# A change to a kernel

A Trainium2 kernel in Tile. Each change is traced through the code before it is run; then its result is given, and at the end why.

## The inputs

The reference program's inputs, by name, type and shape:

~~~text
L0_attn_x: float32 [1, 2048, 256]
L0_attn_W_qkv: float32 [256, 768]
L0_attn_W_o: float32 [256, 256]
L0_ffn_w_gate_up: float32 [2048, 256]
L0_ffn_w_proj: float32 [256, 1024]
L1_attn_Wq: float32 [256, 256]
L1_attn_bq: float32 [256]
L1_attn_Wk: float32 [256, 256]
L1_attn_bk: float32 [256]
L1_attn_Wv: float32 [256, 256]
L1_attn_bv: float32 [256]
L1_attn_Wo: float32 [256, 256]
L1_attn_bo: float32 [256]
L1_ffn_w_gate: float32 [256, 1024]
L1_ffn_w_up: float32 [256, 1024]
L1_ffn_w_down: float32 [1024, 256]
~~~

## The kernel

This version passes the check below. Parts that the changes do not touch are left out, as marked.

~~~python
# ... lines 1 to 3 stand in the diff
import concourse.bass as bass
import concourse.tile as tile
from concourse import mybir
from concourse._compat import with_exitstack
from concourse.masks import make_identity
F32 = mybir.dt.float32
BF16 = mybir.dt.bfloat16
AF = mybir.ActivationFunctionType
ALU = mybir.AluOpType
AX = mybir.AxisListType
PSUM = bass.MemoryType.PSUM
P = 128
S = 2048
E = 256
DC = E // P
H = 16
D = E // H
SLOT = 32
G = 4
F = 1024
FC = F // P
CH = 512
NCH = S // CH
T = CH // P
MASK = -1.0e30
RB = D
RM = D + 1
@with_exitstack
def macaron_kernel(ctx: ExitStack, tc: tile.TileContext, a, out):
    nc = tc.nc
    cpool = ctx.enter_context(tc.tile_pool(name="const", bufs=1))
    wpool = ctx.enter_context(tc.tile_pool(name="weights", bufs=1))
    xpool = ctx.enter_context(tc.tile_pool(name="x", bufs=1))
    ps2 = ctx.enter_context(tc.tile_pool(name="ps2", bufs=2, space=PSUM))
    ps3 = ctx.enter_context(tc.tile_pool(name="ps3", bufs=3, space=PSUM))
    ps1 = ctx.enter_context(tc.tile_pool(name="ps1", bufs=1, space=PSUM))
    def ps_pair(name):
        return ps2.tile([P, 2, CH], F32, tag="pair", name=name)
    def ps_one(name):
# ... lines 43 to 98 stand in the diff
        nc.scalar.activation(aw, wb, AF.Abs)
        sg = qp.tile([P, 512], BF16, tag="sg", name=f"sg{i}")
# ... lines 101 to 106 stand in the diff
        nc.vector.scalar_tensor_tensor(big, sc, 257.0 / 512.0, aw, ALU.mult, ALU.is_lt)
        q = qp.tile([P, 512], BF16, tag="q", name=f"q{i}")
        nc.vector.tensor_tensor(q, big, sg, ALU.mult)
        wh = qp.tile([P, 512], BF16, tag="wh", name=f"wh{i}")
        nc.vector.tensor_tensor(wh, q, sc, ALU.mult)
        df = qp.tile([P, 512], BF16, tag="df", name=f"df{i}")
        nc.vector.tensor_tensor(df, wh, wb, ALU.subtract)
# ... lines 114 to 185 stand in the diff
            for dc in range(DC):
                nc.tensor.matmul(
                    pg[:, half, :],
                    lhsT=wgu[:, dc, half * F + f * P : half * F + (f + 1) * P],
                    rhs=xn[:, dc, :],
                    start=dc == 0,
                    stop=dc == DC - 1,
                )
        return pg
    def down(h, w, dc, name):
        po = ps_one(f"po_{name}_{dc}")
        for f in range(FC):
            nc.tensor.matmul(
                po,
                lhsT=w[:, f, dc * P : (dc + 1) * P],
                rhs=h[:, f, :],
                start=f == 0,
# ... lines 203 to 286 stand in the diff
            va = [
                kv.tile([P, T, H * VW + SLOT - VW], F32, tag=f"va{c}", name=f"va{layer}_{c}")
                for c in range(NCH)
            ]
            qtok = [
# ... lines 292 to 308 stand in the diff
                nc.gpsimd.memset(qt[:, :, :, RM : RM + 1], 0.0)
                if layer == 0:
                    for t in range(T):
                        nc.gpsimd.tensor_copy(qt[:, t, :, RB], slope4)
                for t in range(T):
                    tt = c * T + t
                    kt = ktok[tt % 2]
                    def project(lo, hi):
                        pp = ps_one(f"pp{layer}_{tt}_{lo}")[:, 0 : hi - lo]
                        for dc in range(DC):
                            nc.tensor.matmul(
                                pp,
                                lhsT=xn[:, dc, t * P : (t + 1) * P],
                                rhs=wqkv[:, dc, lo:hi],
                                start=dc == 0,
                                stop=layer == 0 and dc == DC - 1,
                            )
                        if layer == 1:
                            nc.tensor.matmul(
                                pp,
                                lhsT=ones_m[0:1, :],
                                rhs=b_qkv[:, lo:hi],
# ... lines 331 to 334 left out
                    qk = project(0, 2 * E).rearrange("p (h d) -> p h d", d=D)
                    if layer == 0:
# ... lines 337 to 341 left out
                    else:
# ... lines 343 to 349 left out
                        turned = ap.tile([P, 2 * H, D], F32, tag="rs", bufs=1, name=f"rs{tt}")
# ... lines 351 to 364 left out
                    pv = project(2 * E, 3 * E)
                    nc.scalar.copy(
                        va[c][:, t, 0 : H * VW].rearrange("p (h d) -> p h d", d=VW)[:, :, 0:D],
                        pv.rearrange("p (h d) -> p h d", d=D),
                    )
                    yield
                    pt = ps_one(f"ptk{layer}_{tt}").rearrange("p (g s) -> p g s", g=G)
                    for g in range(G):
# ... lines 373 to 377 left out
                    nc.scalar.copy(kT[c][:, :, t * P : (t + 1) * P], pt)
                    yield
                    pt = ps_one(f"ptq{layer}_{tt}").rearrange("p (g s) -> p g s", g=G)
                    for g in range(G):
# ... lines 382 to 385 left out
                        )
                    nc.scalar.copy(qT[:, :, t * P : (t + 1) * P], pt)
                    yield
            mxs = {}
            def mx_unit(n, t, kc, slots):
                c, g = divmod(n, G)
                if n not in mxs:
# ... lines 393 to 398 stand in the diff
                    nc.tensor.matmul(
                        pq,
                        lhsT=qTs[c][r0 : r0 + SLOT, g, t * P : (t + 1) * P],
                        rhs=kT[kc][r0 : r0 + SLOT, g, 0:w],
                        start=True,
                        stop=True,
                    )
                    to = mx[:, t, hh, kc : kc + 1]
                    if kc < c:
                        nc.vector.tensor_reduce(to, pq, AX.X, ALU.max)
                    else:
                        junk = ap.tile(
                            [P, CH], BF16, tag="junk", bufs=1, name=f"jk{layer}_{n}_{t}_{hh}"
                        )
                        nc.vector.tensor_tensor_reduce(
                            out=junk[:, 0:w],
                            in0=pq,
                            in1=mask_w[:, CH - w : CH],
                            scale=1.0,
                            scalar=MASK,
                            op0=ALU.add,
                            op1=ALU.max,
                            accum_out=to,
                        )
            def mx_end(n):
                c, g = divmod(n, G)
# ... lines 425 to 430 left out
                if layer == 0:
                    nc.gpsimd.tensor_tensor(
                        qt[:, :, hs, RM],
                        neg,
                        base4[:, c, hs].unsqueeze(1).to_broadcast([P, T, 4]),
                        ALU.add,
# ... lines 437 to 440 left out
            def mx_turn(n):
                c, g = divmod(n, G)
                pt = ps_one(f"ptm{layer}_{n}")
                for t in range(T):
# ... lines 445 to 449 left out
                qM = ap.tile([P, CH], F32, tag="qM", bufs=3, name=f"qM{layer}_{n}")
                nc.scalar.copy(qM, pt)
                qMs[n] = qM
            def st_pair(n, kb, hp):
                c, g = divmod(n, G)
                kc, t = divmod(kb, T)
                lo = t * P if kc == c else 0
                ps = ps_pair(f"pst{layer}_{n}_{kb}_{hp}")
                for i in range(2):
                    r0 = (2 * hp + i) * SLOT
                    nc.tensor.matmul(
                        ps[:, i, lo:CH],
# ... lines 462 to 480 stand in the diff
                    for i in range(2):
                        h = 4 * g + 2 * hp + i
                        nc.scalar.activation(
                            pT[:, i, lo:CH],
                            ps[:, i, lo:CH],
                            AF.Exp,
                            bias=alibi[:, h, off : off + 1],
                            scale=0.25,
# ... lines 489 to 535 stand in the diff
                else:
# ... lines 537 to 542 stand in the diff
            mx_cum = []
            for n in range(NG):
                c = n // G
                mx_list += [(n, t, kc) for t in range(T) for kc in range(c + 1)]
                mx_cum.append(len(mx_list))
            at_list = []
            at_cum = []
            for n in range(NG):
                at_cum.append(len(at_list))
                at_list += [(n, kb) for kb in range((n // G + 1) * T)]
            knots = [max(a - LEAD, -1) + 1e-6 * n for n, a in enumerate(at_cum)]
            def target(i):
                if i >= knots[-1]:
                    return mx_cum[-1]
                return int(np.interp(i, knots, mx_cum))
            later = []
            now = [0]
            def at(steps, fn, *args):
                later.append((now[0] + steps, fn, args))
            def run_due(all_of=False):
                while True:
                    due = [x for x in later if all_of or x[0] <= now[0]]
                    if not due:
                        return
# ... lines 567 to 666 stand in the diff
    rel = (p + P * (off - (NCH - 1) * T) - CH // 2).astype(f32)
# ... lines 668 to 682 stand in the diff
        "jcol": np.ascontiguousarray(np.arange(S, dtype=f32).reshape(S // P, P).T),
# ... lines 684 to 693 stand in the diff
    from concourse import mybir as _mybir
    from concourse.bass_utils import run_bass_kernel_spmd as _run
    v = {k: np.asarray(x) for k, x in inputs.items()}
    def grouped(w):
        return w.reshape(FC // 4, P, 4, -1).transpose(0, 2, 1, 3).reshape(F, -1)
    arrays = {
        "xT": v["L0_attn_x"][0].T,
# ... lines 701 to 707 stand in the diff
        "w_d1": grouped(v["L1_ffn_w_down"]),
        "w_qkv1": np.concatenate(
# ... lines 710 to 716 stand in the diff
    arrays = {f"in_{k}": np.ascontiguousarray(x) for k, x in arrays.items()}
    nc = _bacc.Bacc("TRN2", target_bir_lowering=False, num_devices=1)
    args = {
        k[3:]: nc.dram_tensor(k, x.shape, _mybir.dt.from_np(x.dtype), kind="ExternalInput").ap()
        for k, x in arrays.items()
    }
    out = nc.dram_tensor("out_dram", (E, S), F32, kind="ExternalOutput").ap()
# ... lines 724 to 726 left out
    return np.ascontiguousarray(r.results[0]["out_dram"].T)[None]
~~~

## The check

Each version is built for the chip and then run in the instruction-level simulator with its race detector on. The run must end, and the outputs must be finite and agree with the reference within bounds. A version can fail by a data race, a semaphore race, a deadlock, NaN or inf, wrong values, a read of memory that it has not written, or a refusal by the build. The simulator fills memory that was never written with NaN and refuses most reads of bytes that still belong to an earlier tile. Tile gives a tile its slot at its first write; tiles of one tag take their slots in the order in which the code first writes them, while other ready work may be reordered; a deadlock over slots is found when the kernel is built.

## Change 1, to the kernel above

~~~diff
--- before.py
+++ after.py
@@ -1,3 +1,4 @@
+from collections import deque
 from contextlib import ExitStack
 import ml_dtypes
 import numpy as np
@@ -43,56 +44,73 @@
         return ps3.tile([P, CH], F32, tag="one", name=name)
     def ps_acc(name):
         return ps1.tile([P, CH], F32, tag="acc", name=name)
-    xs = []
-    for c in range(NCH):
-        x = xpool.tile([P, DC, CH], F32, tag=f"x{c}", name=f"x{c}")
-        nc.sync.dma_start(
-            out=x, in_=a["xT"][:, c * CH : (c + 1) * CH].rearrange("(dc p) s -> p dc s", p=P)
+    ctx.enter_context(
+        tc.manual_schedule(
+            engines={
+                mybir.EngineType.PE,
+                mybir.EngineType.Activation,
+                mybir.EngineType.DVE,
+                mybir.EngineType.Pool,
+            }
         )
-        xs.append(x)
+    )
+    xs = [xpool.tile([P, DC, CH], F32, tag=f"x{c}", name=f"x{c}") for c in range(NCH)]
+    xns = [xpool.tile([P, DC, CH], F32, tag=f"xn{c}", name=f"xn{c}") for c in range(NCH)]
+    def load_x(c, engine):
+        engine.dma_start(
+            out=xs[c], in_=a["xT"][:, c * CH : (c + 1) * CH].rearrange("(dc p) s -> p dc s", p=P)
+        )
     ident = cpool.tile([P, P], F32, name="ident")
     make_identity(nc, ident)
-    mask_w = cpool.tile([P, CH], F32, name="mask_w")
+    mask_w = cpool.tile([P, CH], BF16, name="mask_w")
     nc.gpsimd.memset(mask_w, 0.0)
     nc.gpsimd.affine_select(
         out=mask_w[:, CH - P : CH], in_=mask_w[:, CH - P : CH], compare_op=ALU.is_ge, fill=MASK,
         base=0, pattern=[[-1, P]], channel_multiplier=1,
     )
+    half_m = cpool.tile([P, P], BF16, name="half_m")
+    nc.vector.memset(half_m, 0.0)
+    nc.vector.memset(half_m[0:64, 0:64], 1.0)
+    nc.vector.memset(half_m[64:128, 64:128], 1.0)
     mean_m = cpool.tile([P, P], F32, name="mean_m")
     nc.vector.memset(mean_m, 1.0 / E)
     ones_m = cpool.tile([P, P], F32, name="ones_m")
     nc.vector.memset(ones_m, 1.0)
-    half_m = cpool.tile([P, P], BF16, name="half_m")
-    nc.vector.memset(half_m, 0.0)
-    nc.vector.memset(half_m[0:64, 0:64], 1.0)
-    nc.vector.memset(half_m[64:128, 64:128], 1.0)
     eps_ln = cpool.tile([P, 1], F32, name="eps_ln")
     nc.vector.memset(eps_ln, 1e-5)
     eps_rms = cpool.tile([P, 1], F32, name="eps_rms")
-    nc.vector.memset(eps_rms, float(np.finfo(np.float32).eps))
-    den_m = cpool.tile([P, P], F32, name="den_m")
-    nc.sync.dma_start(out=den_m, in_=a["den_m"])
-    key_of = cpool.tile([P, P // SLOT, P], BF16, name="key_of")
-    nc.sync.dma_start(out=key_of, in_=a["key_of"])
-    after = cpool.tile([P, P // SLOT, P], BF16, name="after")
-    nc.sync.dma_start(out=after, in_=a["after"])
-    slope4 = cpool.tile([P, H], F32, name="slope4")
-    nc.sync.dma_start(out=slope4, in_=a["slope4"])
-    base4 = cpool.tile([P, NCH, H], F32, name="base4")
-    nc.sync.dma_start(out=base4, in_=a["base4"])
-    alibi = cpool.tile([P, H, T * NCH], F32, name="alibi")
-    nc.sync.dma_start(out=alibi, in_=a["alibi"])
-    jcol = cpool.tile([P, S // P], F32, name="jcol")
-    nc.sync.dma_start(out=jcol, in_=a["jcol"])
-    cos_t = cpool.tile([P, S // P, D], F32, name="cos_t")
-    nc.sync.dma_start(out=cos_t, in_=a["cos"])
-    sin_t = cpool.tile([P, S // P, D], F32, name="sin_t")
-    nc.sync.dma_start(out=sin_t, in_=a["sin"])
+    nc.vector.memset(eps_rms, 4 * float(np.finfo(np.float32).eps))
+    lpool = ctx.enter_context(tc.tile_pool(name="ln", bufs=1))
     ffn0_scope = ExitStack()
     w0pool = ffn0_scope.enter_context(tc.tile_pool(name="weights0", bufs=1, side="right"))
     wgu0 = w0pool.tile([P, DC, 2 * F], F32, name="wgu0")
     wp0 = w0pool.tile([P, FC, E], F32, name="wp0")
-    def quantize(raw, dst, qp, i):
+    slope4 = w0pool.tile([P, H], F32, name="slope4")
+    base4 = w0pool.tile([P, NCH, H], F32, name="base4")
+    alibi = w0pool.tile([P, H, T * NCH], F32, name="alibi")
+    jcol = w0pool.tile([P, S // P], F32, name="jcol")
+    block_of = w0pool.tile([P, P], BF16, name="block_of")
+    later_block = w0pool.tile([P, P], BF16, name="later_block")
+    raw_scope = ExitStack()
+    rp = raw_scope.enter_context(tc.tile_pool(name="quant_raw", bufs=6))
+    qp = raw_scope.enter_context(tc.tile_pool(name="quant", bufs=3))
+    def quantize(i):
+        if i < 4 * DC:
+            n, dc = (0, 2, 1, 3)[i // DC], i % DC
+            raw = rp.tile([P, 512], F32, tag="raw", name=f"raw{i}")
+            nc.sync.dma_start(
+                out=raw, in_=a["w_gu0"][dc * P : (dc + 1) * P, n * 512 : (n + 1) * 512]
+            )
+            dst = wgu0[:, dc, n * 512 : (n + 1) * 512]
+        else:
+            n = i - 4 * DC
+            raw = rp.tile([P, 2, E], F32, tag="raw", name=f"raw{i}")
+            nc.sync.dma_start(
+                out=raw,
+                in_=a["w_p0"][n * 2 * P : (n + 1) * 2 * P, :].rearrange("(fc p) d -> p fc d", p=P),
+            )
+            raw = raw.rearrange("p f d -> p (f d)")
+            dst = wp0[:, 2 * n : 2 * n + 2, :].rearrange("p f d -> p (f d)")
         wb = qp.tile([P, 512], BF16, tag="wb", name=f"wb{i}")
         nc.vector.tensor_copy(wb, raw)
         aw = qp.tile([P, 512], BF16, tag="aw", name=f"aw{i}")
@@ -101,6 +119,7 @@
         nc.scalar.activation(sg, wb, AF.Sign)
         ps = ps_one(f"psq{i}")
         nc.tensor.matmul(ps, lhsT=half_m, rhs=aw, start=True, stop=True)
+        yield
         sc = qp.tile([P, 512], BF16, tag="sc", name=f"sc{i}")
         nc.vector.tensor_scalar(sc, ps, 1.0 / 64.0, 1e-8, ALU.mult, ALU.max)
         big = qp.tile([P, 512], BF16, tag="big", name=f"big{i}")
@@ -114,72 +133,49 @@
         wq = qp.tile([P, 512], BF16, tag="wq", name=f"wq{i}")
         nc.vector.tensor_tensor(wq, wb, df, ALU.add)
         nc.scalar.copy(dst, wq)
-    with tc.tile_pool(name="quant_raw", bufs=4) as rp, tc.tile_pool(name="quant", bufs=2) as qp:
-        i = 0
-        for n in range(2 * F // 512):
-            for dc in range(DC):
-                raw = rp.tile([P, 512], F32, tag="raw", name=f"rawg{dc}{n}")
-                nc.sync.dma_start(
-                    out=raw, in_=a["w_gu0"][dc * P : (dc + 1) * P, n * 512 : (n + 1) * 512]
-                )
-                quantize(raw, wgu0[:, dc, n * 512 : (n + 1) * 512], qp, i)
-                i += 1
-        for n in range(FC // 2):
-            raw = rp.tile([P, 2, E], F32, tag="raw", name=f"rawp{n}")
-            nc.sync.dma_start(
-                out=raw,
-                in_=a["w_p0"][n * 2 * P : (n + 1) * 2 * P, :].rearrange("(fc p) d -> p fc d", p=P),
-            )
-            quantize(
-                raw.rearrange("p f d -> p (f d)"),
-                wp0[:, 2 * n : 2 * n + 2, :].rearrange("p f d -> p (f d)"),
-                qp,
-                i,
-            )
-            i += 1
+        yield
     def load_attn(layer):
         wqkv = wpool.tile([P, DC, 3 * E], F32, tag="wqkv", name=f"wqkv{layer}")
-        nc.scalar.dma_start(
-            out=wqkv, in_=a[f"w_qkv{layer}"].rearrange("(dc p) f -> p dc f", p=P)
-        )
-        wo = wpool.tile([P, G, E], F32, tag="wo", name=f"wo{layer}")
-        nc.scalar.dma_start(out=wo, in_=a[f"w_o{layer}"].rearrange("(g p) d -> p g d", p=P))
+        nc.sync.dma_start(out=wqkv, in_=a[f"w_qkv{layer}"].rearrange("(dc p) f -> p dc f", p=P))
+        wo = wpool.tile([P, G // 2, E], F32, tag="wo", name=f"wo{layer}")
+        nc.sync.dma_start(out=wo, in_=a[f"w_o{layer}"].rearrange("(q p) d -> p q d", p=P))
         return wqkv, wo
-    attn_w = {0: load_attn(0)}
-    b_qkv = wpool.tile([1, 3 * E], F32, name="b_qkv")
-    nc.gpsimd.dma_start(out=b_qkv, in_=a["b_qkv1"])
-    b_o = wpool.tile([P, DC], F32, name="b_o")
-    nc.gpsimd.dma_start(out=b_o, in_=a["b_o1"])
-    def layernorm_pieces(c, lp, name, bufs=1):
-        x = xs[c]
-        pm = ps_one(f"pm_{name}")
-        for dc in range(DC):
-            nc.tensor.matmul(pm, lhsT=mean_m, rhs=x[:, dc, :], start=dc == 0, stop=dc == DC - 1)
-        xc = lp.tile([P, DC, CH], F32, tag="xc", bufs=bufs, name=f"xc_{name}")
-        nc.vector.tensor_tensor(
-            xc, x, pm.unsqueeze(1).to_broadcast([P, DC, CH]), ALU.subtract
-        )
-        xn = lp.tile([P, DC, CH], F32, tag="xn", bufs=bufs, name=f"xn_{name}")
-        nc.scalar.activation(xn, xc, AF.Square)
-        yield
-        pv = ps_one(f"pv_{name}")
-        for dc in range(DC):
-            nc.tensor.matmul(pv, lhsT=mean_m, rhs=xn[:, dc, :], start=dc == 0, stop=dc == DC - 1)
-        sd = lp.tile([P, CH], F32, tag="sd", bufs=bufs, name=f"sd_{name}")
-        nc.scalar.activation(sd, pv, AF.Sqrt, bias=eps_ln)
-        nc.vector.reciprocal(sd, sd)
-        nc.vector.tensor_tensor(
-            xn, xc, sd.unsqueeze(1).to_broadcast([P, DC, CH]), ALU.mult
-        )
-        yield
-        return xn
-    def layernorm(c, lp, name):
-        pieces = layernorm_pieces(c, lp, name, bufs=2)
-        while True:
-            try:
-                next(pieces)
-            except StopIteration as end:
-                return end.value
+    background = deque()
+    held = deque()
+    pending = [0] * NCH
+    def pull():
+        if background and next(background[0], "end") == "end":
+            background.popleft()
+    def ready(c):
+        while pending[c]:
+            pull()
+    def layernorm(c, name):
+        pending[c] += 1
+        def pieces():
+            x, xn = xs[c], xns[c]
+            s = lpool.tile([P, CH], F32, tag="s", bufs=2, name=f"s_{name}")
+            nc.gpsimd.tensor_tensor(s, x[:, 0, :], x[:, 1, :], ALU.add)
+            yield
+            pm = ps_one(f"pm_{name}")
+            nc.tensor.matmul(pm, lhsT=mean_m, rhs=s, start=True, stop=True)
+            xc = lpool.tile([P, DC, CH], F32, tag="xc", name=f"xc_{name}")
+            nc.vector.tensor_tensor(
+                xc, x, pm.unsqueeze(1).to_broadcast([P, DC, CH]), ALU.subtract
+            )
+            nc.scalar.activation(xn, xc, AF.Square)
+            v = lpool.tile([P, CH], F32, tag="s", bufs=2, name=f"v_{name}")
+            nc.gpsimd.tensor_tensor(v, xn[:, 0, :], xn[:, 1, :], ALU.add)
+            yield
+            pv = ps_one(f"pv_{name}")
+            nc.tensor.matmul(pv, lhsT=mean_m, rhs=v, start=True, stop=True)
+            sd = lpool.tile([P, CH], F32, tag="s", bufs=2, name=f"sd_{name}")
+            nc.scalar.activation(sd, pv, AF.Sqrt, bias=eps_ln)
+            nc.vector.reciprocal(sd, sd)
+            yield
+            nc.vector.tensor_tensor(xn, xc, sd.unsqueeze(1).to_broadcast([P, DC, CH]), ALU.mult)
+            pending[c] -= 1
+            yield
+        return pieces()
     def gate_up(xn, wgu, f, name):
         pg = ps_pair(f"pg_{name}")
         for half in range(2):
@@ -203,84 +199,141 @@
                 stop=f == FC - 1,
             )
         return po
-    def ffn0(c, lp, hp, name):
-        xn = layernorm(c, lp, name)
-        h = hp.tile([P, FC, CH], F32, tag="h", name=f"h_{name}")
-        pss = ps_acc(f"pss_{name}")
+    def member(xn, wgu, f, to, hp, name):
+        pg = gate_up(xn, wgu, f, f"{name}_{f}")
+        sl = hp.tile([P, CH], F32, tag="sl", bufs=2, name=f"sl_{name}_{f}")
+        nc.scalar.activation(sl, pg[:, 0, :], AF.Silu)
+        nc.vector.tensor_tensor(to, sl, pg[:, 1, :], ALU.mult)
+    def steps0(c, h, hp, name):
+        ss = hp.tile([P, CH], F32, tag="ss", bufs=2, name=f"ss_{name}")
         for f in range(FC):
-            pg = gate_up(xn, wgu0, f, f"{name}_{f}")
-            sl = hp.tile([P, CH], F32, tag="sl", bufs=3, name=f"sl_{name}_{f}")
-            nc.scalar.activation(sl, pg[:, 0, :], AF.Silu)
-            nc.vector.tensor_tensor(h[:, f, :], sl, pg[:, 1, :], ALU.mult)
-            sq = hp.tile([P, CH], F32, tag="sq", bufs=3, name=f"sq_{name}_{f}")
-            nc.gpsimd.tensor_tensor(sq, h[:, f, :], h[:, f, :], ALU.mult)
-            nc.tensor.matmul(pss, lhsT=ones_m, rhs=sq, start=f == 0, stop=f == FC - 1)
-        inv = hp.tile([P, CH], F32, tag="inv", bufs=2, name=f"inv_{name}")
-        nc.scalar.activation(inv, pss, AF.Sqrt, bias=eps_rms, scale=1.0 / F)
+            member(xns[c], wgu0, f, h[:, f, :], hp, name)
+            if f == 0:
+                nc.gpsimd.tensor_tensor(ss, h[:, f, :], h[:, f, :], ALU.mult)
+            else:
+                sq = hp.tile([P, CH], F32, tag="sq", bufs=2, name=f"sq_{name}_{f}")
+                nc.scalar.activation(sq, h[:, f, :], AF.Square)
+                nc.gpsimd.tensor_tensor(ss, ss, sq, ALU.add)
+            yield
+        return ss
+    def tail0(c, h, ss, hp, name):
+        pss = ps_one(f"pss_{name}")
+        nc.tensor.matmul(pss, lhsT=ones_m, rhs=ss, start=True, stop=True)
+        inv = hp.tile([P, CH], F32, tag="inv", name=f"inv_{name}")
+        nc.scalar.activation(inv, pss, AF.Sqrt, bias=eps_rms, scale=4.0 / F)
         nc.vector.reciprocal(inv, inv)
+        yield
         for dc in range(DC):
             po = down(h, wp0, dc, name)
             y = hp.tile([P, CH], F32, tag="y", bufs=2, name=f"y_{name}_{dc}")
             nc.vector.tensor_tensor(y, po, inv, ALU.mult)
-            nc.vector.scalar_tensor_tensor(
-                xs[c][:, dc, :], y, 0.5, xs[c][:, dc, :], ALU.mult, ALU.add
-            )
-    def ffn1(c, lp, hp, name):
-        wgu1, wd1 = w1
-        xn = layernorm(c, lp, name)
-        h = hp.tile([P, FC, CH], F32, tag="h", name=f"h_{name}")
+            nc.gpsimd.tensor_tensor(xs[c][:, dc, :], y, xs[c][:, dc, :], ALU.add)
+            yield
+    def steps1(c, h, hp, name, sparse):
         for q in range(FC // 4):
             hr = hp.tile([P, 4, CH], F32, tag="hr", bufs=2, name=f"hr_{name}_{q}")
             for r in range(4):
-                pg = gate_up(xn, wgu1, 4 * q + r, f"{name}_{q}{r}")
-                sl = hp.tile([P, CH], F32, tag="sl", bufs=3, name=f"sl_{name}_{q}{r}")
-                nc.scalar.activation(sl, pg[:, 0, :], AF.Silu)
-                nc.vector.tensor_tensor(hr[:, r, :], sl, pg[:, 1, :], ALU.mult)
-            ab = hp.tile([P, 4, CH], F32, tag="ab", bufs=2, name=f"ab_{name}_{q}")
-            nc.scalar.activation(ab, hr, AF.Abs)
-            ge = hp.tile([P, 6, CH], BF16, tag="ge", bufs=2, name=f"ge_{name}_{q}")
-            at = 0
-            for m in range(3):
-                n = 3 - m
-                nc.vector.tensor_tensor(
-                    ge[:, at : at + n, :],
-                    ab[:, m : m + 1, :].to_broadcast([P, n, CH]),
-                    ab[:, m + 1 : 4, :],
-                    ALU.is_ge,
-                )
-                at += n
-            ct = hp.tile([P, 4, CH], BF16, tag="ct", bufs=2, name=f"ct_{name}_{q}")
-            nc.vector.tensor_tensor(ct[:, 0, :], ge[:, 0, :], ge[:, 1, :], ALU.add)
-            nc.vector.tensor_tensor(ct[:, 0, :], ct[:, 0, :], ge[:, 2, :], ALU.add)
-            nc.vector.tensor_tensor(ct[:, 1, :], ge[:, 0, :], ge[:, 3, :], ALU.subtract)
-            nc.vector.tensor_tensor(ct[:, 1, :], ct[:, 1, :], ge[:, 4, :], ALU.subtract)
-            nc.vector.tensor_tensor(ct[:, 2:4, :], ge[:, 1:3, :], ge[:, 3:5, :], ALU.add)
-            nc.vector.tensor_tensor(ct[:, 2, :], ct[:, 2, :], ge[:, 5, :], ALU.subtract)
-            nc.vector.tensor_tensor(ct[:, 3, :], ct[:, 3, :], ge[:, 5, :], ALU.add)
-            for r, (bound, op) in enumerate(
-                ((2.0, ALU.is_ge), (-1.0, ALU.is_le), (0.0, ALU.is_le), (1.0, ALU.is_le))
-            ):
-                nc.vector.scalar_tensor_tensor(
-                    h[:, 4 * q + r, :], ct[:, r, :], bound, hr[:, r, :], op, ALU.mult
-                )
+                member(xns[c], w1[0], 4 * q + r, hr[:, r, :], hp, name)
+                if r == 3:
+                    sparse.append(sparsify(h[:, 4 * q : 4 * q + 4, :], hr, hp, f"{name}_{q}"))
+                yield
+    def sparsify(h, hr, hp, name):
+        ab = hp.tile([P, 4, CH], F32, tag="ab", bufs=1, name=f"ab_{name}")
+        nc.scalar.activation(ab, hr, AF.Abs)
+        ge = hp.tile([P, 6, CH], BF16, tag="ge", bufs=2, name=f"ge_{name}")
+        at = 0
+        for m in range(3):
+            n = 3 - m
+            nc.vector.tensor_tensor(
+                ge[:, at : at + n, :],
+                ab[:, m : m + 1, :].to_broadcast([P, n, CH]),
+                ab[:, m + 1 : 4, :],
+                ALU.is_ge,
+            )
+            at += n
+            if m == 0:
+                yield
+        ct = hp.tile([P, 4, CH], BF16, tag="ct", bufs=2, name=f"ct_{name}")
+        nc.gpsimd.tensor_tensor(ct[:, 0, :], ge[:, 0, :], ge[:, 1, :], ALU.add)
+        nc.gpsimd.tensor_tensor(ct[:, 0, :], ct[:, 0, :], ge[:, 2, :], ALU.add)
+        nc.gpsimd.tensor_tensor(ct[:, 1, :], ge[:, 0, :], ge[:, 3, :], ALU.subtract)
+        nc.gpsimd.tensor_tensor(ct[:, 1, :], ct[:, 1, :], ge[:, 4, :], ALU.subtract)
+        yield
+        nc.vector.tensor_tensor(ct[:, 2:4, :], ge[:, 1:3, :], ge[:, 3:5, :], ALU.add)
+        nc.vector.tensor_tensor(ct[:, 2, :], ct[:, 2, :], ge[:, 5, :], ALU.subtract)
+        nc.vector.tensor_tensor(ct[:, 3, :], ct[:, 3, :], ge[:, 5, :], ALU.add)
+        bounds = ((2.0, ALU.is_ge), (-1.0, ALU.is_le), (0.0, ALU.is_le), (1.0, ALU.is_le))
+        for r in (2, 3, 0, 1):
+            bound, op = bounds[r]
+            nc.vector.scalar_tensor_tensor(h[:, r, :], ct[:, r, :], bound, hr[:, r, :], op, ALU.mult)
+            if r == 3:
+                yield
+        yield
+    def tail1(c, h, name):
+        yield
         for dc in range(DC):
-            po = down(h, wd1, dc, name)
+            po = down(h, w1[1], dc, name)
             nc.vector.scalar_tensor_tensor(
                 xs[c][:, dc, :], po, 0.5, xs[c][:, dc, :], ALU.mult, ALU.add
             )
-    def attention(layer):
+            yield
+    def feed_forwards(stages):
+        with tc.tile_pool(name=f"ffn_{stages[0][1]}", bufs=1) as hp:
+            tail = None
+            for s, (kind, stage) in enumerate(stages):
+                when = (0, 1, 3) if kind == 0 else (0, 2, 4)
+                for c in range(NCH):
+                    ready(c)
+                    name = f"{stage}_{c}"
+                    h = hp.tile([P, FC, CH], F32, tag="h", bufs=2, name=f"h_{name}")
+                    sparse = deque()
+                    if kind == 0:
+                        work = steps0(c, h, hp, name)
+                    else:
+                        work = steps1(c, h, hp, name, sparse)
+                    for f in range(FC):
+                        next(work)
+                        if tail:
+                            if f in tail[0]:
+                                next(tail[1])
+                            if f == tail[0][-1]:
+                                tail[2]()
+                                tail = None
+                        for k in range(2):
+                            if sparse and next(sparse[0], "end") == "end":
+                                sparse.popleft()
+                        if quants:
+                            for k in range(2):
+                                next(quants[0])
+                            quants.popleft()
+                        pull()
+                        if len(background) > 1 and not sparse:
+                            pull()
+                    if kind == 0:
+                        try:
+                            next(work)
+                        except StopIteration as end:
+                            rest = tail0(c, h, end.value, hp, name)
+                    else:
+                        rest = tail1(c, h, name)
+                    for p in sparse:
+                        for _ in p:
+                            pass
+                    def done(c=c, s=s):
+                        if s == len(stages) - 1:
+                            ending(c, stages[s][1])
+                        else:
+                            background.append(layernorm(c, f"{stages[s + 1][1]}_{c}"))
+                    tail = (when, rest, done)
+            for _ in tail[1]:
+                pass
+            tail[2]()
+    def attention(layer, following):
         wqkv, wo = attn_w[layer]
         VW = D + 1
-        engines = {
-            mybir.EngineType.PE,
-            mybir.EngineType.Activation,
-            mybir.EngineType.DVE,
-            mybir.EngineType.Pool,
-        }
         with ExitStack() as st:
             kv = st.enter_context(tc.tile_pool(name=f"kv{layer}", bufs=1))
             ap = st.enter_context(tc.tile_pool(name=f"at{layer}", bufs=2))
-            st.enter_context(tc.manual_schedule(engines=engines))
             kT = [
                 kv.tile([P, G, CH], F32, tag=f"kT{c}", name=f"kT{layer}_{c}") for c in range(NCH)
             ]
@@ -292,17 +345,19 @@
                 kv.tile([P, T, H, SLOT], F32, tag=f"qt{i}", name=f"qt{layer}_{i}") for i in range(2)
             ]
             ktok = [kv.tile([P, H, SLOT], F32, tag=f"kt{i}", name=f"kt{layer}_{i}") for i in range(2)]
-            for c in range(NCH):
-                nc.gpsimd.memset(va[c], 1.0)
             for i in range(2):
                 nc.gpsimd.memset(qtok[i], 0.0)
                 nc.gpsimd.memset(ktok[i], 0.0)
                 nc.gpsimd.memset(ktok[i][:, :, RM : RM + 1], 1.0)
+            for c in range(NCH):
+                nc.gpsimd.memset(va[c], 1.0)
+            acc = ps_acc(f"pav{layer}")
             qTs = {}
             qMs = {}
-            yTs = {}
+            zts = {}
+            zs = {}
             def prep(c):
-                xn = yield from layernorm_pieces(c, ap, f"a{layer}_{c}")
+                xn = xns[c]
                 qt = qtok[c % 2]
                 qT = ap.tile([P, G, CH], F32, tag="qT", bufs=2, name=f"qT{layer}_{c}")
                 qTs[c] = qT
@@ -393,6 +448,7 @@
                     mxs[n] = ap.tile([P, T, 4, NCH], F32, tag="mx", name=f"mx{layer}_{n}")
                 mx = mxs[n]
                 w = (t + 1) * P if kc == c else CH
+                pqs = []
                 for hh in slots:
                     r0 = hh * SLOT
                     pq = ps_one(f"pq{layer}_{n}_{t}_{kc}_{hh}")[:, 0:w]
@@ -462,19 +518,23 @@
                         lhsT=kT[kc][r0 : r0 + SLOT, g, t * P : (t + 1) * P],
                         rhs=qMs[n][r0 : r0 + SLOT, lo:CH],
                         start=True,
-                        stop=kc < c,
+                        stop=not (layer == 0 and kc == c),
                     )
-                if kc == c:
-                    for j in range(P // SLOT):
-                        for i in range(2):
-                            r0 = (2 * hp + i) * SLOT
-                            nc.tensor.matmul(
-                                ps[:, i, lo : lo + (j + 1) * SLOT],
-                                lhsT=key_of[r0 : r0 + SLOT, j, :],
-                                rhs=after[r0 : r0 + SLOT, j, 0 : (j + 1) * SLOT],
-                                start=False,
-                                stop=j == P // SLOT - 1,
-                            )
+                return ps
+            def exp_pair(n, kb, hp, ps):
+                c, g = divmod(n, G)
+                kc, t = divmod(kb, T)
+                lo = t * P if kc == c else 0
+                if layer == 0 and kc == c:
+                    for i in range(2):
+                        r0 = (2 * hp + i) * SLOT
+                        nc.tensor.matmul(
+                            ps[:, i, lo : lo + P],
+                            lhsT=block_of[r0 : r0 + SLOT, :],
+                            rhs=later_block[r0 : r0 + SLOT, :],
+                            start=False,
+                            stop=True,
+                        )
                 pT = ap.tile([P, 2, CH], F32, tag="pT", bufs=5, name=f"pT{layer}_{n}_{kb}_{hp}")
                 if layer == 0:
                     off = kb - c * T + (NCH - 1) * T
@@ -489,47 +549,68 @@
                         )
                 else:
                     nc.scalar.activation(pT[:, :, lo:CH], ps[:, :, lo:CH], AF.Exp, scale=0.25)
+                if kc == c:
+                    nc.gpsimd.affine_select(
+                        out=pT[:, :, lo : lo + P],
+                        in_=pT[:, :, lo : lo + P],
+                        compare_op=ALU.is_ge,
+                        fill=0.0,
+                        base=0,
+                        pattern=[[0, 2], [1, P]],
+                        channel_multiplier=-1,
+                    )
                 return pT
-            def av_part(n, kb, pTs, acc, part):
+            def av_part(n, kb, pTs, part):
                 c, g = divmod(n, G)
                 kc, t = divmod(kb, T)
                 lo = t * P if kc == c else 0
                 mid = (lo + CH) // 2 if CH - lo > CH // 2 else CH
                 a, b = ((lo, mid), (mid, CH))[part]
-                if a == b:
-                    return
-                for hh in range(4):
-                    v0 = (4 * g + hh) * VW
-                    nc.tensor.matmul(
-                        acc[hh * SLOT : (hh + 1) * SLOT, a:b],
-                        lhsT=va[kc][:, t, v0 : v0 + SLOT],
-                        rhs=pTs[hh // 2][:, hh % 2, a:b],
-                        start=kb == 0 and part == 0,
-                        stop=kb == (c + 1) * T - 1,
-                        skip_group_check=True,
+                if a < b:
+                    for hh in range(4):
+                        v0 = (4 * g + hh) * VW
+                        nc.tensor.matmul(
+                            acc[hh * SLOT : (hh + 1) * SLOT, a:b],
+                            lhsT=va[kc][:, t, v0 : v0 + SLOT],
+                            rhs=pTs[hh // 2][:, hh % 2, a:b],
+                            start=kb == 0 and part == 0,
+                            stop=kb == (c + 1) * T - 1,
+                            skip_group_check=True,
+                        )
+                if part == 0 and kc == c:
+                    divide(n, t)
+            def divide(n, t):
+                c, g = divmod(n, G)
+                q, r = divmod(g, 2)
+                if (c, q) not in zts:
+                    zts[c, q] = ap.tile(
+                        [P, CH // SLOT, SLOT], F32, tag="zt", name=f"zt{layer}_{c}_{q}"
                     )
-            def sums_end(n, acc):
-                y = ap.tile([P, CH], F32, tag="y", name=f"y{layer}_{n}")
-                nc.scalar.copy(y, acc)
-                return y
-            def divide(n, y):
-                c, g = divmod(n, G)
-                if g == 0:
-                    yTs[c] = ap.tile([P, G, CH], F32, tag="yT", bufs=1, name=f"yT{layer}_{c}")
-                pden = ps_one(f"pden{layer}_{n}")
-                nc.tensor.matmul(pden, lhsT=den_m, rhs=y, start=True, stop=True)
-                rd = ap.tile([P, CH], F32, tag="rd", bufs=1, name=f"rd{layer}_{n}")
-                nc.vector.reciprocal(rd, pden)
-                nc.gpsimd.tensor_tensor(yTs[c][:, g, :], y, rd, ALU.mult)
+                yt = ap.tile([P, P // SLOT, SLOT], F32, tag="yt", bufs=3, name=f"yt{layer}_{n}_{t}")
+                nc.vector.transpose(
+                    yt.rearrange("p b s -> p (b s)"), acc[:, t * P : (t + 1) * P]
+                )
+                rd = ap.tile([P, P // SLOT], F32, tag="rd", bufs=3, name=f"rd{layer}_{n}_{t}")
+                nc.vector.reciprocal(rd, yt[:, :, D])
+                nc.gpsimd.tensor_tensor(
+                    zts[c, q][:, t * T : (t + 1) * T, r * D : (r + 1) * D],
+                    yt[:, :, 0:D],
+                    rd.unsqueeze(2).to_broadcast([P, P // SLOT, D]),
+                    ALU.mult,
+                )
+            def turn_back(c, q):
+                if q == 0:
+                    zs[c] = ap.tile([P, G // 2, CH], F32, tag="z", bufs=1, name=f"z{layer}_{c}")
+                nc.vector.transpose(zs[c][:, q, :], zts.pop((c, q)).rearrange("p b s -> p (b s)"))
             def output(c, dc):
                 po = ps_one(f"pwo{layer}_{c}_{dc}")
-                for g in range(G):
+                for q in range(G // 2):
                     nc.tensor.matmul(
                         po,
-                        lhsT=wo[:, g, dc * P : (dc + 1) * P],
-                        rhs=yTs[c][:, g, :],
-                        start=g == 0,
-                        stop=g == G - 1,
+                        lhsT=wo[:, q, dc * P : (dc + 1) * P],
+                        rhs=zs[c][:, q, :],
+                        start=q == 0,
+                        stop=q == G // 2 - 1,
                     )
                 if layer == 0:
                     nc.vector.tensor_tensor(xs[c][:, dc, :], po, xs[c][:, dc, :], ALU.add)
@@ -537,6 +618,8 @@
                     nc.vector.scalar_tensor_tensor(
                         xs[c][:, dc, :], po, b_o[:, dc : dc + 1], xs[c][:, dc, :], ALU.add, ALU.add
                     )
+                if dc == DC - 1:
+                    (held if c else background).append(layernorm(c, f"{following}_{c}"))
             NG = NCH * G
             LEAD = 3
             mx_list = []
@@ -567,100 +650,124 @@
                     later.remove(due[0])
                     due[0][1](*due[0][2])
             prepared = {}
-            def pull(c, k):
-                for _ in range(k):
-                    if c < NCH and c in prepared:
-                        if next(prepared[c], "end") == "end":
-                            del prepared[c]
-                            return
+            def drain(c):
+                while c in prepared:
+                    if next(prepared[c], "end") == "end":
+                        del prepared[c]
             pos = [0]
             def mx_next(slots):
                 n, t, kc = mx_list[pos[0]]
-                while n // G in prepared:
-                    pull(n // G, 1)
+                drain(n // G)
                 mx_unit(n, t, kc, slots)
                 if 3 in slots:
                     pos[0] += 1
                     if pos[0] == mx_cum[n]:
                         mx_end(n)
                         at(1, mx_turn, n)
+            ready(0)
             prepared[0] = prep(0)
-            pull(0, 1000)
+            drain(0)
             while pos[0] < target(-1):
                 mx_next((0, 1, 2, 3))
+                pull()
                 now[0] += 1
                 run_due()
-            acc = None
             last = None
+            def turned(n):
+                if n % 2 == 1:
+                    c, q = divmod(n // 2, G // 2)
+                    at(2, turn_back, c, q)
+                    if q == G // 2 - 1:
+                        for dc in range(DC):
+                            at(3 + dc, output, c, dc)
             for i, (n, kb) in enumerate(at_list):
                 c, g = divmod(n, G)
                 if g == 0 and kb == 0 and c + 1 < NCH:
+                    ready(c + 1)
                     prepared[c + 1] = prep(c + 1)
                 if n not in qMs:
                     run_due(all_of=True)
                 more = target(i) - pos[0]
-                rate = -(-18 // (3 * (c + 1) * T))
+                rate = -(-16 // (3 * (c + 1) * T))
                 pTs = [None, None]
-                pTs[1] = st_pair(n, kb, 1)
+                ps = st_pair(n, kb, 1)
                 if more > 0:
                     mx_next((0, 1))
+                pTs[1] = exp_pair(n, kb, 1, ps)
                 if last:
                     av_part(*last, 0)
-                pTs[0] = st_pair(n, kb, 0)
+                ps = st_pair(n, kb, 0)
                 if more > 0:
                     mx_next((2, 3))
+                pTs[0] = exp_pair(n, kb, 0, ps)
                 if last:
                     av_part(*last, 1)
                     if last[0] != n:
-                        at(1, divide, last[0], sums_end(last[0], last[3]))
-                        if last[0] % G == G - 1:
-                            for dc in range(DC):
-                                at(3 + dc, output, last[0] // G, dc)
+                        turned(last[0])
                 for _ in range(more - 1):
                     mx_next((0, 1, 2, 3))
                 run_due()
-                pull(c + 1, rate)
-                if kb == 0:
-                    acc = ps_acc(f"pav{layer}_{n}")
-                last = (n, kb, pTs, acc)
+                for _ in range(rate):
+                    if c + 1 in prepared and next(prepared[c + 1], "end") == "end":
+                        del prepared[c + 1]
+                if c + 1 not in prepared:
+                    pull()
+                last = (n, kb, pTs)
                 now[0] += 1
             av_part(*last, 0)
             av_part(*last, 1)
-            divide(last[0], sums_end(last[0], last[3]))
+            turned(last[0])
             run_due(all_of=True)
-            for dc in range(DC):
-                output(NCH - 1, dc)
-    def feed_forward(one, name):
-        with tc.tile_pool(name=f"ln_{name}", bufs=2) as lp, tc.tile_pool(
-            name=f"h_{name}", bufs=2
-        ) as hp:
-            for c in range(NCH):
-                one(c, lp, hp, f"{name}_{c}")
-    feed_forward(ffn0, "f0")
-    attention(0)
+            background.extend(held)
+            held.clear()
+    def ending(c, stage):
+        if stage == "f3":
+            nc.sync.dma_start(
+                out=out[:, c * CH : (c + 1) * CH].rearrange("(dc p) s -> p dc s", p=P), in_=xs[c]
+            )
+        else:
+            background.append(layernorm(c, f"after_{stage}_{c}"))
+    load_x(0, nc.scalar)
+    first = layernorm(0, "f0_0")
+    quants = deque(quantize(i) for i in range(6 * DC))
+    for k in range(4):
+        q = quants.popleft()
+        next(q)
+        next(first)
+        next(q)
+    for c in range(1, NCH):
+        load_x(c, nc.scalar)
+        background.append(layernorm(c, f"f0_{c}"))
+    for t, k in (
+        (slope4, "slope4"), (base4, "base4"), (alibi, "alibi"), (jcol, "jcol"),
+        (block_of, "block_of"), (later_block, "later_block"),
+    ):
+        nc.gpsimd.dma_start(out=t, in_=a[k])
+    attn_w = {0: load_attn(0)}
+    w1 = None
+    feed_forwards([(0, "f0")])
+    raw_scope.close()
+    attention(0, "f1")
     attn_w[1] = load_attn(1)
     w1pool = ctx.enter_context(tc.tile_pool(name="weights1", bufs=1))
     wgu1 = w1pool.tile([P, DC, 2 * F], F32, name="wgu1")
-    nc.gpsimd.dma_start(out=wgu1, in_=a["w_gu1"].rearrange("(dc p) f -> p dc f", p=P))
+    nc.sync.dma_start(out=wgu1, in_=a["w_gu1"].rearrange("(dc p) f -> p dc f", p=P))
     wd1 = w1pool.tile([P, FC, E], F32, name="wd1")
-    nc.gpsimd.dma_start(out=wd1, in_=a["w_d1"].rearrange("(fc p) d -> p fc d", p=P))
+    nc.sync.dma_start(out=wd1, in_=a["w_d1"].rearrange("(fc p) d -> p fc d", p=P))
     w1 = (wgu1, wd1)
-    feed_forward(ffn0, "f1")
+    cos_t = w1pool.tile([P, S // P, D], F32, name="cos_t")
+    sin_t = w1pool.tile([P, S // P, D], F32, name="sin_t")
+    b_qkv = w1pool.tile([1, 3 * E], F32, name="b_qkv")
+    b_o = w1pool.tile([P, DC], F32, name="b_o")
+    for t, k in ((cos_t, "cos"), (sin_t, "sin"), (b_qkv, "b_qkv1"), (b_o, "b_o1")):
+        nc.sync.dma_start(out=t, in_=a[k])
+    feed_forwards([(0, "f1"), (1, "f2")])
     ffn0_scope.close()
-    feed_forward(ffn1, "f2")
-    attention(1)
-    feed_forward(ffn1, "f3")
-    for c in range(NCH):
-        nc.sync.dma_start(
-            out=out[:, c * CH : (c + 1) * CH].rearrange("(dc p) s -> p dc s", p=P), in_=xs[c]
-        )
+    attention(1, "f3")
+    feed_forwards([(1, "f3")])
 def _constants():
     f32 = np.float32
-    bf16 = ml_dtypes.bfloat16
     slopes = (2.0 ** (-8.0 / np.arange(1, H + 1))).astype(f32)
-    den = np.zeros((P, P), f32)
-    for r in range(P):
-        den[r // SLOT * SLOT + D, r] = 1.0
     base = (np.arange(NCH) * CH + CH // 2).astype(f32)
     p = np.arange(P)[:, None, None]
     off = np.arange(T * NCH)[None, None, :]
@@ -668,15 +775,15 @@
     theta = np.power(10000.0, -(np.arange(0, D, 2) / D)).astype(f32).repeat(2)
     angles = np.arange(S, dtype=f32)[:, None] * theta[None, :]
     sign = np.tile(np.array([-1.0, 1.0], f32), D // 2)
-    key = np.arange(P)[:, None] % SLOT + SLOT * np.arange(P // SLOT)[None, :]
-    key_of = (key[:, :, None] == np.arange(P)).astype(bf16)
-    after = np.where(key[:, :, None] > np.arange(P), f32(MASK), f32(0)).astype(bf16)
+    b = np.arange(P)[:, None] % SLOT
+    block = np.arange(P)[None, :] // SLOT
+    block_of = (b == block).astype(ml_dtypes.bfloat16)
+    later_block = np.where((b > block) & (b < P // SLOT), f32(MASK), f32(0))
     def by_tile(v):
         return np.ascontiguousarray(v.reshape(S // P, P, D).transpose(1, 0, 2))
     return {
-        "den_m": den,
-        "key_of": key_of,
-        "after": after,
+        "block_of": block_of,
+        "later_block": later_block.astype(ml_dtypes.bfloat16),
         "slope4": np.tile(4 * slopes, (P, 1)),
         "base4": np.tile((4 * slopes)[None, :] * base[:, None], (P, 1, 1)),
         "alibi": np.ascontiguousarray(slopes[None, :, None] * rel),
@@ -684,10 +791,8 @@
         "cos": by_tile(np.cos(angles)),
         "sin": by_tile(np.sin(angles) * sign),
     }
-def _slots(w):
-    out = np.zeros((H, SLOT, w.shape[1]), w.dtype)
-    out[:, :D] = w.reshape(H, D, -1)
-    return out.reshape(H * SLOT, -1)
+def _pairs(w):
+    return w.reshape(G // 2, 2, 4, D, -1).transpose(0, 2, 1, 3, 4).reshape(H * D, -1)
 def kernel(**inputs):
     import concourse.bacc as _bacc
     import concourse.tile as _tile
@@ -701,7 +806,7 @@
         "w_gu0": v["L0_ffn_w_gate_up"].T,
         "w_p0": v["L0_ffn_w_proj"].T,
         "w_qkv0": v["L0_attn_W_qkv"],
-        "w_o0": _slots(v["L0_attn_W_o"]),
+        "w_o0": _pairs(v["L0_attn_W_o"]),
         "w_gu1": np.concatenate(
             [grouped(v["L1_ffn_w_gate"].T).T, grouped(v["L1_ffn_w_up"].T).T], axis=1
         ),
@@ -710,7 +815,7 @@
             [v["L1_attn_Wq"].T, v["L1_attn_Wk"].T, v["L1_attn_Wv"].T], axis=1
         ),
         "b_qkv1": np.concatenate([v["L1_attn_bq"], v["L1_attn_bk"], v["L1_attn_bv"]])[None, :],
-        "w_o1": _slots(v["L1_attn_Wo"].T),
+        "w_o1": _pairs(v["L1_attn_Wo"].T),
         "b_o1": v["L1_attn_bo"].reshape(DC, P).T,
     }
     arrays.update(_constants())
~~~

### Trace

1. Hunks in diff order.
   - `deque` import.
   - `manual_schedule` over PE, Activation, DVE and Pool for the whole kernel; `xs` without loads, new `xns`, `load_x`.
   - `mask_w` to BF16. `den_m`, `key_of`, `after` gone. `slope4`, `base4`, `alibi`, `jcol`, `block_of`, `later_block` in `w0pool`. `eps_rms` times 4.
   - `quantize(i)` becomes a generator (`raw` 6 slots, `quant` 3).
   - `wo` is [P,2,E]. `layernorm` runs in pieces (tags `s` x2, `xc` x1) with `background`, `held`, `pending`.
   - FFN split into `steps0/tail0`, `steps1/sparsify/tail1`, `feed_forwards`.
   - Attention: one `acc` per layer, `exp_pair` with block mask and `affine_select`, `divide` by DVE transposes (`yt`, `rd`, `zt`), `turn_back` (`z`), new `output`.
   - Driver order, constants and `_pairs`.

2. Quantized weights in time? `first` gets four `next` calls in the `for k in range(4)` loop, reaching its fourth `yield`, so `pending[0]` is 0. Quants 0 to 3 are done then: `(0, 2, 1, 3)[i // DC]` gives column groups 0 and 2, the gate and up halves for f=0..3. In chunk 0, f=0..3 runs i=4..7 (groups 1, 3), before f=4 reads them. f=4..7 runs i=8..11, filling all of `wp0`. The first `down` is in the tail at f=1 of chunk 1. `psq` stays live over one yield, with only `pm` or `pv` beside it among 3 slots.

3. Layernorm slots. Only `background[0]` advances, so `s`, `v`, `sd` of one norm rotate through 2 slots: `s` is last read by the `pm` matmul and `v` by the `pv` matmul, both issued before the next need. `xc` is released by the last multiply, before the next norm's `xc`. No cycle on in-order engines.

4. Can `ready(c)` spin for ever? `pending[c]` rises when `layernorm` is called. In attention, norms for c>0 go to `held`, but `ready(c + 1)` comes before `output(c + 1, 1)`, so what it awaits is in `background`. `background.extend(held)` precedes the next FFN. In `[(0,"f1"),(1,"f2")]`, `done` of chunk 3 of f1 runs at f=3 of f2 chunk 0, long before `ready(3)`.
   Is `xns[c]` overwritten while still read? The next norm is appended after the chunk's tail (FFN) or its last `output` (attention), when all `gate_up` or `prep` reads of it are already issued; tile tracking orders the write after them.

5. FFN trips. `steps0` yields 8 times and the ninth `next` returns `ss`. `tail0` has three yields, served at f=0,1,3; `tail1` three at 0,2,4. At f=0 the new `ss` takes slot 2 while the old is read. `h` has 2 slots: chunk c's is finished by f=4 of c+1, before c+2. `hr`: two per chunk, both flushed by `for p in sparse`. `ab` has one slot, but `sparse[0]` finishes before `sparse[1]` starts. Scaling: sqrt(4·ss/F + 4·eps) is twice the rms, so `inv` carries the removed 0.5.

6. Mask. Layer 0 diagonal: `block_of` rows with p%32<4 select key block b; `later_block` is MASK for b above the query's block. K=32 at r0, M=128, N=128, `start=False` after `start=True` in the same bank: adds. Same-block future keys stay until `affine_select`, whose value is query minus key ≥ 0: keep. Overflow first? The largest slope is 2^-0.5 = 0.707, times 31 about 22: the exponent stays small. Layer 1 has no ALiBi and no block mask; overflow would need a future score some 88 above the causal maximum after scaling, unlikely with normalised inputs. The fill then zeroes those entries. `pT` needs 4 of 5 slots.

7. `acc` completeness. Diagonal t=0: lo=0, mid=256, block 0:128 done in part 0. t=1: lo=128, mid=320, covers 128:256. t=2: CH-lo=256 is not above 256, mid=512. t=3: 384:512. Each block has all its keys at `divide(n, t)`. All 128 partitions come from four 32-row outputs. Is reading mid-group a fault? The Trainium skill's PSUM page allows a synchronised read of a partial sum. Part 1 writes the same bank on PE while DVE reads; that collision is shut by Tile's same-bank serialization within a tensor.
   Next head group: kb=0, part 0 has `start=True`, clearing the whole bank's bits in each quadrant; part 1 overwrites. The last group's part 1 is empty, and `divide(n,3)` was issued before the new start, so its read is ordered first.

8. Layout. `yt[hh*32+s, b, d] = acc[hh*32+d, b*32+s]`; column D=16 is the sum from the `va` ones (VW=17). The last slice ends at 15·17+32=287, the tile's width. `zt` gets blocks 4t..4t+3 and columns r·16..: all of [16,32] after r=0,1. The transpose back gives partition hh·32+r·16+d, column blk·32+s. `_pairs` transposes (q,r,hh,d) to (q,hh,r,d): the same rows. The VectorE transpose handles 32x32 blocks; 128 and 512 divide. It reads fp32 PSUM and writes SBUF; GpSimd touches only SBUF in `divide`.

9. Delays. `turn_back` at +2, `output` at +3 and +4; with `all_of` the list runs in insertion order, so both `turn_back` calls precede `output`. `z` has one slot: the next chunk's first `turn_back` comes at least 16 steps later for c=1. `zt` with 2 slots: the third tile starts after n=3, the first was read near n=2.

10. Space, layer 1: const 2,824; weights 8,192; x 32,768; ln 8,192; w1 29,704; kv 71,616; printed `ap` 46,592+9,776. Sum 209,664, against about 208 KiB: about 3,000 left for hidden `ap` tiles. Before it was 206,928 plus the same hidden tiles, so growth is 2,736. The hidden rotary lines could add one 2,048 tile and still fit. FFN f1/f2: 81,680+26,496+96,256 = 204,432, fits. PSUM: 4+3+1 banks.

11. Scopes. Does anything of `w0pool` outlive its close before attention(1)? `slope4`, `base4` sit under `layer == 0`, and the ALiBi `exp_pair` too; `jcol`'s use is in left-out lines, presumably the layer 0 branch. Left pools close last-in first-out: FFN pool, then `raw_scope`.

12. Weighing. Nothing printed fails. The riskiest new access is the DVE transpose of `acc` mid-accumulation, closed as to its data by the part 0 column ranges and as to a bank collision by same-bank ordering. Residual risks: layer 1 SBUF space with unseen tiles, and an objection to a transpose or group. Forecast: the version should pass.

Verdict before the run: it passes the check (chance of passing: 80 in 100).

### Result

The version passed the check. It also gave the right result on a Trainium2 chip.

## Why change 1 passed

A near version produced NaN or inf:

~~~text
NonfiniteError: dt.float32@pst0_3_0_1_1862_set+512:[[1024, 128], [1, 512]]_acted has 2 nonfinite elements, 0.0030517578125%
~~~

From that version to this one (the hunks that bear on the fault; 2 others are left out):

~~~diff
--- before.py
+++ after.py
@@ -89,4 +90,6 @@
     alibi = w0pool.tile([P, H, T * NCH], F32, name="alibi")
     jcol = w0pool.tile([P, S // P], F32, name="jcol")
+    block_of = w0pool.tile([P, P], BF16, name="block_of")
+    later_block = w0pool.tile([P, P], BF16, name="later_block")
     raw_scope = ExitStack()
     rp = raw_scope.enter_context(tc.tile_pool(name="quant_raw", bufs=6))
@@ -516,6 +519,21 @@
                         rhs=qMs[n][r0 : r0 + SLOT, lo:CH],
                         start=True,
-                        stop=True,
+                        stop=not (layer == 0 and kc == c),
                     )
+                return ps
+            def exp_pair(n, kb, hp, ps):
+                c, g = divmod(n, G)
+                kc, t = divmod(kb, T)
+                lo = t * P if kc == c else 0
+                if layer == 0 and kc == c:
+                    for i in range(2):
+                        r0 = (2 * hp + i) * SLOT
+                        nc.tensor.matmul(
+                            ps[:, i, lo : lo + P],
+                            lhsT=block_of[r0 : r0 + SLOT, :],
+                            rhs=later_block[r0 : r0 + SLOT, :],
+                            start=False,
+                            stop=True,
+                        )
                 pT = ap.tile([P, 2, CH], F32, tag="pT", bufs=5, name=f"pT{layer}_{n}_{kb}_{hp}")
                 if layer == 0:
@@ -721,4 +741,5 @@
     for t, k in (
         (slope4, "slope4"), (base4, "base4"), (alibi, "alibi"), (jcol, "jcol"),
+        (block_of, "block_of"), (later_block, "later_block"),
     ):
         nc.gpsimd.dma_start(out=t, in_=a[k])
@@ -755,7 +776,13 @@
     angles = np.arange(S, dtype=f32)[:, None] * theta[None, :]
     sign = np.tile(np.array([-1.0, 1.0], f32), D // 2)
+    b = np.arange(P)[:, None] % SLOT
+    block = np.arange(P)[None, :] // SLOT
+    block_of = (b == block).astype(ml_dtypes.bfloat16)
+    later_block = np.where((b > block) & (b < P // SLOT), f32(MASK), f32(0))
     def by_tile(v):
         return np.ascontiguousarray(v.reshape(S // P, P, D).transpose(1, 0, 2))
     return {
+        "block_of": block_of,
+        "later_block": later_block.astype(ml_dtypes.bfloat16),
         "slope4": np.tile(4 * slopes, (P, 1)),
         "base4": np.tile((4 * slopes)[None, :] * base[:, None], (P, 1, 1)),
~~~

The easiest break is the layer 0 exponential on a diagonal block. `affine_select` zeroes future keys only after `AF.Exp`, and the row maximum is causal, so ALiBi raises a future key above that maximum by the slope times its distance, up to 127 keys in the 128-key block. For head 15 the slope is 2^-0.5 = 0.707. At 127 keys ahead the ALiBi term alone is about 89.8, above the fp32 exp limit of about 88.7.

The near version lacked the `block_of`/`later_block` matmul. Its message names `pst0_3_0_1` at `+512`: n=3, kb=0, hp=1 and, read as an element offset, i=1, which is head 4·3+2+1 = 15. Two of 128·512 = 65,536 elements is 0.00305%, as the message says.

In the passing version that matmul, with `start=False`, adds -1e30 wherever `(b > block)` holds, before `AF.Exp`. At most 31 future keys ahead remain, an ALiBi rise of 21.9. `stop=not (layer == 0 and kc == c)` leaves the group open for it. The earlier kernel masked every future key before the exponential with `key_of` and `after`. The deciding rule comes from the code's arithmetic and the message's nonfinite check. On a chip the later fill would likely have replaced those infs (not run).

The trace in hindsight. Step 6 decided it: it asked "Overflow first?" and bounded the remaining rise at 31·0.707, about 22. It did not compute the unmasked case, 127·0.707 = 89.8, and step 12 ranked the transpose of `acc` as riskier.

Step 5 is false in "both flushed by `for p in sparse`". The first sparsify generator starts at f=3 and is exhausted at f=5 inside the f loop; only the second reaches the flush. `hr` stays safe.

Step 11 guessed at `jcol` in left-out lines, step 10 at hidden `ap` tiles, step 6 at layer 1 score sizes. The pass settles space, the scope close and the mid-group transpose for this build and input; the chip run gave right values.

To carry over. When a causal mask moves from before the exponential to a fill after it, bound the largest future score minus the causal row maximum, using the steepest ALiBi slope times the farthest unmasked key distance, against the fp32 exp limit.
